# A change to a kernel

A Trainium2 kernel in raw Bass. Each change is traced through the code before it is run; then its result is given, and at the end why.

## The inputs

From the reference program:

~~~python
kernel_name = 'mk_decoder_postln_d1_seqx_r8_96b1c9'
~~~

The reference program's inputs, by name, type and shape:

~~~text
x: float32 [8, 128, 512]
ctx_1024: float32 [8, 128, 128]
mask_SxS2_ff0: float32 [128, 128]
L0_attn_attn_qkvw: float32 [512, 1536]
L0_attn_attn_qkvb: float32 [1536]
L0_attn_attn_ow: float32 [512, 512]
L0_attn_attn_ob: float32 [512]
L0_ffn_weight: float32 [512, 512]
L0_ffn_bias: float32 [512]
L0_ffn_gate_w: float32 [8, 512]
L0_ffn_in_channel_scale: float32 [8, 512]
L0_ffn_out_channel_scale: float32 [8, 512]
~~~

## The kernel

This version passes the check below. Parts that the changes do not touch are left out, as marked.

~~~python
from contextlib import ExitStack
import concourse.bass as bass
from concourse import mybir
F32 = mybir.dt.float32
F32R = mybir.dt.float32r
BF16 = mybir.dt.bfloat16
ALU = mybir.AluOpType
ACT = mybir.ActivationFunctionType
AX = mybir.AxisListType
P = 128
B = 8
GB = 2
NG = B // GB
TOK = GB * P
H = 512
KT = H // P
HEADS = 32
HD = H // HEADS
KVH = 8
HT = P // HD
E = 8
NPART = 3
SR = 6 * HD
SM = SR + NPART
VW = 32
NP = 2
EPS = 1e-5
LOWEST = -3.0e38
QBLK = 3 * H
# ... lines 30 to 54 left out
    def before(self, i, unit):
        lag = self.slot[unit][1]
        if isinstance(i, int):
            return self.count[unit, i + lag]
        base, per = self.count[unit, 1], self.count[unit, 2] - self.count[unit, 1]
        return i * per + (base + (lag - 1) * per)
    def bank(self, *name):
        return self.slot[name][0]
    def wait_full(self, eng, i, *name):
        eng.wait_ge(self.full[self.bank(*name)], self.before(i, name) + 1)
    def wait_emptied(self, eng, i, *name):
        eng.wait_ge(self.empty[self.bank(*name)], self.before(i, name) + 1)
    def wait_free(self, eng, i, *name):
        n = self.before(i, name)
        if not isinstance(n, int) or n > 0:
            eng.wait_ge(self.empty[self.bank(*name)], n)
    def is_full(self, *name):
        return self.full[self.bank(*name)], 1
    def is_empty(self, *name):
        return self.empty[self.bank(*name)], 1
NOT_IN_RING = ("xb", "lc", "n1", "n2", "n3")
ORDER_C = [("small",)] + [("swt", k) for k in range(4)]
def schedule():
    s = []
    def a(name, *idx, lag=0):
        s.append(("A", lag, name, *idx))
    def b(name, *idx):
        s.append(("B", 1, name, *idx))
# ... lines 83 to 85 left out
    b("xt", 0); b("ctx")
    a("op", 1, lag=1)
    a("q", 1)
    a("n1", 1, lag=1)
    a("v", 0)
    b("xt", 1)
    a("xb")
    a("q", 2)
    a("q", 3)
    for g in range(8):
        b("s", 0, g)
        if g == 3:
            a("v", 1)
    a("lc")
    for g in range(8):
        b("s", 1, g)
        if g == 3:
            b("mt", 0)
    beside = {
        (0, 1): lambda: b("mt", 1),
        (1, 1): lambda: b("ot", 0, 0), (1, 2): lambda: b("ot", 0, 1), (1, 3): lambda: a("mt", 0), (1, 4): lambda: b("n2", 0),
    }
    for j in range(3):
        a("s", 0, j)
    for q in range(GB):
        for j in range(HT):
            n = q * HT + j + 3
# ... lines 113 to 115 left out
            if j >= 1:
                b("pv", q, j - 1)
            if (q, j) in beside:
                beside[q, j]()
        b("pv", q, HT - 1)
    beside = {
        (0, 0): [("B", "ot", 1, 0)], (0, 1): [("B", "ot", 1, 1)], (0, 2): [("A", "mt", 1)],
        (0, 3): [("B", "n2", 1)],
        (0, 5): [("B", "cx", 0)], (0, 6): [("B", "cx", 1)], (0, 7): [("B", "rl")],
        (1, 0): [("A", "ot", 0, 0)], (1, 1): [("A", "ot", 0, 1), ("B", "rt")],
        (1, 3): [("A", "ct", 0)], (1, 4): [("B", "rr")],
        (1, 5): [("A", "op", 0)], (1, 6): [("B", "is", 0)], (1, 7): [("B", "is", 1)],
    }
# ... lines 129 to 131 left out
            if j >= 1:
                a("pv", q, j - 1)
            for th, *name in beside.get((q, j), []):
                (a if th == "A" else b)(*name)
        a("pv", q, HT - 1)
    a("n1", 0)
    b("os", 0)
    b("ff", 0)
    a("ot", 1, 0)
    a("ot", 1, 1)
    b("os", 1)
    b("ff", 1)
    b("n3", 0)
    b("n3", 1)
    return s
def first_turn():
    s = [x for x in schedule() if x[1] == 0]
    def insert(at, steps):
        k = s.index(at)
        s[k:k] = [("C", 0, *x) for x in steps]
    insert(("A", 0, "q", 0), [("small",)])
    insert(("A", 0, "q", 2), [("mask",), ("ow",)])
    insert(("A", 0, "s", 0, 0), [("sign",)])
    insert(("A", 0, "s", 1, 0), [("swt", 0), ("swt", 1)])
    insert(("A", 0, "st", 0, 0), [("swt", 2), ("swt", 3), ("scales",)])
    return s
def all_turns():
    return [(0, first_turn())] + [(t, schedule()) for t in range(1, NG)] + [(NG, [x for x in schedule() if x[1] == 1])]
def full_order(thread):
    return [tuple(x[2:]) for x in schedule() if x[0] == thread and x[2] not in NOT_IN_RING + ("pv",)]
def decoder_layer(nc, x, ctx_1024, mask, qkvw, qkvb, ow, ob, fw, fb, gate_w, in_cs, out_cs, out, scr_q, scr_k, scr_x, scr_c):
    es = ExitStack()
    with es:
        def sb(name, shape, dt):
            return es.enter_context(nc.sbuf_tensor(name, shape, dt))
        def sem(name):
            return es.enter_context(nc.semaphore(name))
# ... lines 169 to 183 left out
        idf = sb("idf", [P, P], F32)
# ... lines 185 to 190 left out
        xb = sb("xb", [P, GB, H], F32)
        xH = sb("xH", [P, KT, TOK], F32R)
        xL = sb("xL", [P, KT, TOK], F32R)
        qs = sb("qs", [P, HT, KT, TOK], BF16)
        ks = sb("ks", [P, HT, KT, TOK], BF16)
        qp = sb("qp", [P, NPART, KT, TOK], BF16)
        kp = sb("kp", [P, NPART, KT, TOK], BF16)
# ... lines 198 to 203 left out
        mra = sb("mra", [NPART * HEADS, GB, P], BF16)
# ... lines 205 to 207 left out
        rda = sb("rda", [P, HEADS], F32)
        x1 = sb("x1", [P, GB, H], F32)
        sta = sb("sta", [P, 6], F32)
        mva = sb("mva", [P, GB, 2], F32)
        rsa = sb("rsa", [P, GB, 2], F32)
        c_in = sb("c_in", [P, GB, P], F32)
        c_perm = sb("c_perm", [P, GB, P], F32)
        qx = sb("qx", [P, GB, HT, KT, P], BF16)
        kx = sb("kx", [P, KVH, TOK], BF16)
        cp = sb("cp", [P, NPART, TOK], BF16)
        rc = sb("rc", [P, TOK], F32)
        wide_b = sb("wide_b", [P, 2, H], F32)
        vx = sb("vx", [P, GB, KVH, VW], F32)
        pb = sb("pb", [P, NP, H], F32)
        nmb = sb("nmb", [P, GB, HEADS], F32)
        npb = sb("npb", [P, GB, NPART, HEADS], BF16)
        nrb = sb("nrb", [P, 2, HEADS], F32)
        mrb = sb("mrb", [NPART * HEADS, GB, P], BF16)
# ... lines 226 to 233 left out
        sl = sb("sl", [P, GB], F32)
        rl = sb("rl", [P, GB], F32)
        rt = sb("rt", [P, GB, E], F32)
        rtH = sb("rtH", [P, GB, E], F32R)
        rts = sb("rts", [P, GB, 4, E], F32)
        rT = sb("rT", [4 * E, TOK], F32R)
        osb = sb("osb", [P, H], F32)
        def at(name, shape, dt, host, skip=0):
            return nc.alloc_sbuf_tensor_at(name, shape, dt, offset=nc.lookup_mloc(host).addr + skip)
        KB = 1024
        wraw = at("wraw", [P, KT, QBLK], F32, qs)
        oraw = at("oraw", [P, KT, H], F32, qx)
        fraw = at("fraw", [P, KT, H], F32, qx, 8 * KB)
        sgn = at("sgn", [P, KT, H], BF16, kx)
        icr = at("icr", [4 * E, H], F32, pb)
        ocr = at("ocr", [4 * E, H], F32, pb, 2 * KB)
        cshi = at("cshi", [4 * E, H], F32R, wide_b)
        cslo = at("cslo", [4 * E, H], F32, wide_b, 2 * KB)
        graw = at("graw", [E, H], F32, x2)
        braw = at("braw", [2 * KT, P], F32, x2, 2 * KB)
        bperm = at("bperm", [2 * KT, P], F32, x2, 3 * KB)
# ... lines 255 to 258 left out
        bank_a = [es.enter_context(nc.psum_tensor(f"bank_a{k}", [P, H], F32)) for k in range(4)]
        bank_b = [es.enter_context(nc.psum_tensor(f"bank_b{k}", [P, H], F32)) for k in range(4)]
        turns = all_turns()
        ra = Ring("A", [sem(f"full_a{k}") for k in range(4)], [sem(f"empty_a{k}") for k in range(4)], turns)
        rb = Ring("B", [sem(f"full_b{k}") for k in range(4)], [sem(f"empty_b{k}") for k in range(4)], turns)
        def pa_bank(*name):
            return bank_a[ra.bank(*name)]
        def pb_bank(*name):
            return bank_b[rb.bank(*name)]
        ld_small, ld_mask, ld_ow, ld_fw, ld_cs = (sem(n) for n in ("ld_small", "ld_mask", "ld_ow", "ld_fw", "ld_cs"))
# ... lines 269 to 271 left out
        ow_high, ow_low, signs, masks = sem("ow_high"), sem("ow_low"), sem("signs"), sem("masks")
        scale_step, scales, ones_a, ones_b, picks = sem("scale_step"), sem("scales"), sem("ones_a"), sem("ones_b"), sem("picks")
        ident_step, ones_row, rows_a, rows_b = sem("ident_step"), sem("ones_row"), sem("rows_a"), sem("rows_b")
        x_loaded, xb_made, xh_made = sem("x_loaded"), sem("xb_made"), sem("xh_made")
        a_first, a_second, a_third = sem("a_first"), sem("a_second"), sem("a_third")
        q_stored, k_stored, q_stacked, k_stacked = sem("q_stored"), sem("k_stored"), sem("q_stacked"), sem("k_stacked")
        max_split_a, max_parts_a, max_stacked_a = sem("max_split_a"), sem("max_parts_a"), sem("max_stacked_a")
        pv_a, recip_a, ch_made = sem("pv_a"), sem("recip_a"), sem("ch_made")
        ln_a, rstd_step_a, rstd_a, x1_made = sem("ln_a"), sem("rstd_step_a"), sem("rstd_a"), sem("x1_made")
        c_loaded, c_permuted, vx_made = sem("c_loaded"), sem("c_permuted"), sem("vx_made")
        bias_permuted = sem("bias_permuted")
        b_first, b_second, b_third = sem("b_first"), sem("b_second"), sem("b_third")
        c_first, c_second, c_third = sem("c_first"), sem("c_second"), sem("c_third")
        x_stored, c_stored, x_stacked, c_stacked = sem("x_stored"), sem("c_stored"), sem("x_stacked"), sem("c_stacked")
        max_split_b, max_parts_b, max_stacked_b = sem("max_split_b"), sem("max_parts_b"), sem("max_stacked_b")
        pv_b, recip_b = sem("pv_b"), sem("recip_b")
        ln_b, rstd_step_b, rstd_b, x2_made, x2_biased = sem("ln_b"), sem("rstd_step_b"), sem("rstd_b"), sem("x2_made"), sem("x2_biased")
        top_made, exp_made, route_step, route_made = sem("top_made"), sem("exp_made"), sem("route_step"), sem("route_made")
        zh_made, zl_made, y_made, out_stored = sem("zh_made"), sem("zl_made"), sem("y_made"), sem("out_stored")
        def permuted(ap):
            return ap.rearrange("p (h d) -> p d h", d=HD)
        def by_head(ap):
            return ap.rearrange("p (m h d) -> p m h d", m=KT, d=HD)
        def tile_permuted(ap):
            return ap.rearrange("p (m d h) -> p m h d", m=KT, d=HD)
        def tokens(b):
            return slice(b * P, (b + 1) * P)
        def w_views(dst, src, kt, blk):
            to, of = dst[:, kt, blk * H:(blk + 1) * H], src[:, kt, blk * H:(blk + 1) * H]
            if blk == 2:
                return to, of
            return to.rearrange("p (m d h) -> p m d h", m=KT, d=HD), of.rearrange("p (m h d) -> p m d h", m=KT, d=HD)
        block = es.enter_context(nc.Block())
        @block.sync
        def _(sp):
            def load_x(i):
                sp.dma_start(x_in[:], x[GB * i:GB * (i + 1)].rearrange("b p f -> p b f")).then_inc(x_loaded, 16)
            def load_c(i):
                sp.dma_start(c_in[:], ctx_1024[GB * i:GB * (i + 1)].rearrange("b p f -> p b f")).then_inc(c_loaded, 16)
            def stack(dst, scratch, lows_first, done):
                n = 2 if lows_first else 0
                for row, first, last in ((0, 0, NPART), (3, n // 2, n // 2 + 2), (5, n, n + 1)):
                    src = scratch[first * HD:last * HD]
                    sp.dma_start(dst[row * HD:(row + last - first) * HD], src).then_inc(done, 16)
            load_x(0)
            wv = qkvw.rearrange("(kt p) n -> p kt n", p=P)
# ... lines 318 to 322 left out
            sp.dma_start(oraw[:], ow.rearrange("(kt p) n -> p kt n", p=P)).then_inc(ld_ow, 16)
            sp.dma_start(fraw[:], fw.rearrange("(ot p) n -> p ot n", p=P)).then_inc(ld_fw, 16)
            for t, steps in turns:
                for thread, lag, *step in steps:
                    i = ib = t - lag
                    name = step[0]
                    if thread == "B" and name == "xt":
                        b = step[1]
                        sp.wait_ge(b_third, GB * ib + b + 1)
                        part = slice(b * H, (b + 1) * H)
                        sp.dma_start(scr_x[ib].rearrange("(c d) h f -> (d h) c f", d=HD)[:, :, part],
                                     kp[:].rearrange("p c m t -> p c (m t)")[:, :, part]).then_inc(x_stored, 16)
                        sp.wait_ge(x_stored, 16 * (GB * ib + b + 1))
                        if ib > 0:
                            rb.wait_full(sp, ib - 1, "ff", 1)
                        stack(qx[:, b].rearrange("r h m t -> r h (m t)"), scr_x[ib][:, :, part], True, x_stacked)
                    elif thread == "B" and name == "ctx":
                        sp.wait_ge(c_third, ib + 1)
                        sp.dma_start(scr_c[ib].rearrange("(c d) h f -> (d h) c f", d=HD), cp[:]).then_inc(c_stored, 16)
                        sp.wait_ge(c_stored, 16 * (ib + 1))
                        stack(kx[:], scr_c[ib], False, c_stacked)
                    elif thread == "A" and step == ["q", 1]:
# ... lines 345 to 349 left out
                    elif thread == "A" and step == ["q", 3]:
                        sp.wait_ge(a_third, 4 * i + 4)
                        sp.dma_start(scr_k[i].rearrange("(c d) h f -> (d h) c f", d=HD),
                                     kp[:].rearrange("p c m t -> p c (m t)")).then_inc(k_stored, 16)
                        sp.wait_ge(k_stored, 16 * (i + 1))
                        stack(ks[:].rearrange("r h m t -> r h (m t)"), scr_k[i], False, k_stacked)
                    elif thread == "A" and name == "xb":
                        if i < NG - 1:
                            ra.wait_full(sp, i, "xt", 1)
                            sp.wait_ge(xb_made, GB * (i + 1))
                            load_x(i + 1)
                    elif name == "mt":
                        b = step[1]
                        k, src, dst, done, ring = (i, mra, qs, max_stacked_a, ra) if thread == "A" else (ib, mrb, qx, max_stacked_b, rb)
                        ring.wait_emptied(sp, k, "mt", b)
                        for c in range(NPART):
                            row = dst[SR + c:SR + c + 1, :, :, tokens(b)] if thread == "A" else dst[SR + c:SR + c + 1, b]
                            sp.dma_start(row.rearrange("r h m t -> r (h m) t"),
                                         src[c * HEADS:(c + 1) * HEADS, b, :]).then_inc(done, 16)
                    elif thread == "A" and name == "lc":
                        if i > 0:
                            rb.wait_full(sp, i - 1, "ctx")
                            sp.wait_ge(vx_made, GB * i)
                        load_c(i)
                    elif thread == "C" and name == "ow":
                        sp.wait_ge(ones_row, 1)
                        sp.wait_ge(w_low, 3 * KT)
                        sp.dma_start(ks[SR:SM].rearrange("r h m t -> r (h m) t"),
                                     one_row[:].rearrange("r (o t) -> r o t", o=1).broadcast_to([NPART, HT * KT, TOK])).then_inc(rows_a, 16)
                    elif thread == "C" and step == ["swt", 3]:
                        rb.wait_full(sp, 0, "swt", 3)
                        sp.dma_start(kx[SR:SM], one_row[:].rearrange("r (o t) -> r o t", o=1).broadcast_to([NPART, KVH, TOK])).then_inc(rows_b, 16)
                    elif thread == "B" and name == "n3":
                        b = step[1]
# ... lines 384 to 387 left out
        def _(pool):
            n = 0
            pool.memset(idf[:], 0.0).then_inc(ident_step, 1)
            pool.wait_ge(ident_step, 1)
            pool.affine_select(out=idf[:], in_=idf[:], compare_op=ALU.not_equal, fill=1.0, base=0,
# ... lines 393 to 404 left out
            def split_max(i, b, ring, nm, np_, nr, steps_done, parts_done):
                base = 3 * (GB * i + b)
                ring.wait_emptied(pool, i, "s", b, HT - 1)
                pool.tensor_copy(np_[:, b, 0, :], nm[:, b, :]).then_inc(steps_done, 1)
                pool.wait_ge(steps_done, base + 1)
                pool.tensor_tensor(nr[:, 0, :], nm[:, b, :], np_[:, b, 0, :], ALU.subtract).then_inc(steps_done, 1)
                pool.wait_ge(steps_done, base + 2)
                pool.tensor_copy(np_[:, b, 1, :], nr[:, 0, :]).then_inc(steps_done, 1)
                pool.wait_ge(steps_done, base + 3)
                pool.tensor_tensor(np_[:, b, 2, :], nr[:, 0, :], np_[:, b, 1, :], ALU.subtract).then_inc(parts_done, 1)
            def rstd(n, mv, rs, stats, step_done, done):
                pool.wait_ge(stats, 3 * n + 3)
                pool.tensor_scalar(rs[:, 0:1], mv[:, 1:2], EPS, None, ALU.add).then_inc(step_done, 1)
                pool.wait_ge(step_done, n + 1)
                pool.tensor_tensor(rs[:, 1:2], rs[:, 0:1], half[:, 0:1], ALU.pow).then_inc(done, 1)
            for t, steps in turns:
                for thread, lag, *step in steps:
                    i = ib = t - lag
                    name = step[0]
                    if thread == "A" and name == "xb":
# ... lines 425 to 429 left out
                        for b in range(GB):
                            pool.tensor_tensor(xb[:, b, :], x_in[:, b, :], obias[:], ALU.add).then_inc(xb_made, 1)
                    elif thread == "A" and name == "q":
                        j = step[1]
# ... lines 434 to 436 left out
                        pool.tensor_tensor(part[:, 2 * slot:2 * slot + 2, :], wide_a[:, j % 2].rearrange("p (m t) -> p m t", m=2),
                                           mid, ALU.subtract).then_inc(a_third, 1)
                    elif thread == "A" and name == "mt":
                        split_max(i, step[1], ra, nma, npa, nra, max_split_a, max_parts_a)
                    elif thread == "A" and name == "op":
                        rstd(GB * i + step[1], mva[:, step[1]], rsa[:, step[1]], ln_a, rstd_step_a, rstd_a)
                    elif thread == "B" and name == "xt":
                        u = step[1]
                        if u == 0:
                            pool.wait_ge(c_loaded, 16 * (ib + 1))
                            for b in range(GB):
                                pool.tensor_copy(c_perm[:, b, :].rearrange("p (d g) -> p d g", d=HD), permuted(c_in[:, b, :])).then_inc(c_permuted, 1)
                        pool.wait_ge(b_second, GB * ib + u + 1)
                        pool.tensor_tensor(kp[:, 0, 2 * u:2 * u + 2, :], wide_b[:, u].rearrange("p (m t) -> p m t", m=2),
                                           kp[:, 1, 2 * u:2 * u + 2, :], ALU.subtract).then_inc(b_third, 1)
                    elif thread == "B" and name == "ctx":
                        pool.wait_ge(c_second, ib + 1)
                        pool.tensor_tensor(cp[:, 2, :], rc[:], cp[:, 1, :], ALU.subtract).then_inc(c_third, 1)
                        pool.wait_ge(c_loaded, 16 * (ib + 1))
                        if ib > 0:
                            pool.wait_ge(pv_b, GB * KVH * ib)
                        for b in range(GB):
                            pool.tensor_copy(vx[:, b, :, 0:HD], c_in[:, b, :].rearrange("p (g d) -> p g d", d=HD)).then_inc(vx_made, 1)
                    elif thread == "B" and name == "mt":
                        split_max(ib, step[1], rb, nmb, npb, nrb, max_split_b, max_parts_b)
                    elif thread == "B" and name == "ot" and step[2] == 1:
                        rstd(2 * GB * ib + step[1], mvb[:, step[1]], rsb[:, step[1]], ln_b, rstd_step_b, rstd_b)
                    elif thread == "B" and step == ["cx", 1]:
                        rb.wait_full(pool, ib, "cx", 1)
# ... lines 466 to 469 left out
                    elif thread == "B" and name == "is":
                        u = step[1]
                        pool.wait_ge(zh_made, 2 * ib + u + 1)
                        pool.tensor_tensor(zL[:, 2 * u:2 * u + 2, :], zf[:, 2 * u:2 * u + 2, :],
                                           zH[:, 2 * u:2 * u + 2, :].bitcast(F32), ALU.subtract).then_inc(zl_made, 1)
                    elif thread == "B" and name == "ff":
                        rstd(2 * GB * ib + GB + step[1], mvb[:, step[1]], rsb[:, step[1]], ln_b, rstd_step_b, rstd_b)
                    elif thread == "C" and name == "ow":
                        pool.wait_ge(ow_high, KT)
                        for kt in range(KT):
                            pool.tensor_tensor(owL[:, kt, :], oraw[:, kt, :], owH[:, kt, :].bitcast(F32), ALU.subtract).then_inc(ow_low, 1)
        @block.scalar
        def _(act):
# ... lines 483 to 489 left out
            for blk in range(3):
                act.wait_ge(ld_w[blk], 16)
                for kt in range(KT):
                    act.activation(*w_views(wH, wraw, kt, blk), ACT.Copy).then_inc(w_high, 1)
            for t, steps in turns:
                for thread, lag, *step in steps:
                    i = ib = t - lag
                    name = step[0]
                    if thread == "A" and name == "xt":
                        u = step[1]
                        ra.wait_full(act, i, *step)
                        act.activation(xH[:, 2 * u:2 * u + 2, :], pa_bank(*step)[:].rearrange("p (m t) -> p m t", m=2), ACT.Copy).then_inc(xh_made, 1)
                    elif thread == "A" and name == "q":
                        j = step[1]
                        dst, slot, stored = (qp[:, 2], j, q_stored) if j < 2 else (kp[:, 0], j - 2, k_stored)
                        ra.wait_full(act, i, *step)
                        if i == 0 and j == 0:
                            rb.wait_emptied(act, 0, "small")
                        if i > 0:
                            act.wait_ge(stored, 16 * i)
                            if j >= 2:
                                act.wait_ge(x_stored, 16 * GB * i)
                        for m in range(2):
                            last = act.activation(dst[:, 2 * slot + m, :], pa_bank(*step)[:, m * TOK:(m + 1) * TOK], ACT.Identity,
                                                  bias=bqk[:, 2 * j + m:2 * j + m + 1])
                        last.then_inc(a_first, 1)
                    elif name == "st":
                        b, j = step[1:]
                        k, ring, bank, pr, pv, scale = ((i, ra, pa_bank, pa, pv_a, HD ** -0.5) if thread == "A"
                                                        else (ib, rb, pb_bank, pb, pv_b, 1.0))
                        n = (GB * k + b) * HT + j
                        ring.wait_full(act, k, *step)
                        if n >= NP:
                            act.wait_ge(pv, n - NP + 1)
                        if thread == "B" and n == 0:
                            act.wait_ge(scales, 2)
                        act.activation(pr[:, n % NP, :], bank(*step)[:], ACT.Exp, scale=scale).then_inc(*ring.is_empty(*step))
                    elif name == "pv" and step[2] % 4 == 3:
                        b, u = step[1], step[2] // 4
                        k, ring, bank, wide, pv = (i, ra, pa_bank, wide_a, pv_a) if thread == "A" else (ib, rb, pb_bank, wide_b, pv_b)
                        act.wait_ge(pv, (GB * k + b) * HT + 4 * u + 4)
                        act.activation(wide[:, u, :], bank("pv", b, u)[:], ACT.Copy).then_inc(*ring.is_empty("pv", b, u))
                    elif thread == "A" and name == "ct":
                        ra.wait_full(act, i, *step)
                        act.activation(cH[:], pa_bank(*step)[:].rearrange("p (k t) -> p k t", k=KT), ACT.Copy).then_inc(ch_made, 1)
                    elif thread == "B" and name == "xt":
                        u = step[1]
                        rb.wait_full(act, ib, *step)
                        act.wait_ge(k_stored, 16 * (ib + 1))
                        act.activation(kp[:, 2, 2 * u:2 * u + 2, :], pb_bank(*step)[:].rearrange("p (m t) -> p m t", m=2), ACT.Copy,
                                       scale=HD ** -0.5).then_inc(b_first, 1)
                    elif thread == "B" and name == "ctx":
                        rb.wait_full(act, ib, *step)
                        if ib > 0:
                            act.wait_ge(c_stored, 16 * ib)
                        act.activation(cp[:, 0, :], pb_bank(*step)[:, 0:TOK], ACT.Copy).then_inc(c_first, 1)
                    elif thread == "B" and name == "cx":
                        u = step[1]
                        rb.wait_full(act, ib, *step)
                        act.activation(x2T[:, 2 * u:2 * u + 2, :], pb_bank(*step)[:].rearrange("p (m t) -> p m t", m=2), ACT.Copy).then_inc(*rb.is_empty(*step))
                    elif thread == "B" and name == "rl":
                        rb.wait_full(act, ib, *step)
                        act.activation(lg[:], pb_bank(*step)[0:E, 0:TOK], ACT.Copy).then_inc(*rb.is_empty(*step))
                    elif thread == "B" and name == "rt":
                        act.wait_ge(top_made, ib + 1)
# ... lines 555 to 557 left out
                    elif thread == "B" and name == "rr":
                        rb.wait_full(act, ib, *step)
                        act.activation(rT[:], pb_bank(*step)[0:4 * E, 0:TOK], ACT.Copy).then_inc(*rb.is_empty(*step))
                    elif thread == "B" and name == "is":
                        u = step[1]
# ... lines 563 to 579 left out
        def _(dve):
# ... lines 581 to 588 left out
            def deviations(n, v, b):
                dve.wait_ge(ln_b, 3 * n + 1)
                dve.bn_stats(stb[:], v).then_inc(ln_b, 1)
                dve.wait_ge(ln_b, 3 * n + 2)
                dve.bn_aggr(mvb[:, b], stb[:]).then_inc(ln_b, 1)
            def normalise(n, v, b, done):
                dve.wait_ge(rstd_b, n + 1)
                dve.tensor_scalar(v, v, mvb[:, b, 0:1], rsb[:, b, 1:2], ALU.subtract, ALU.mult).then_inc(done, 1)
            for t, steps in turns:
                for thread, lag, *step in steps:
# ... lines 599 to 636 left out
                    elif thread == "A" and name == "ot":
# ... lines 638 to 643 left out
                        dve.tensor_tensor(cx[:].rearrange("p (c u s d) -> p u s c d", c=KT, u=2, d=HD)[:, u], v[:, :, :, 0:HD],
                                          rd.broadcast_to([P, 4, 4, HD]), ALU.mult).then_inc(*ra.is_empty(*step))
                    elif thread == "A" and name == "ct":
                        dve.wait_ge(ch_made, GB * i + step[1] + 1)
                        dve.tensor_tensor(cL[:], pa_bank(*step)[:].rearrange("p (k t) -> p k t", k=KT), cH[:].bitcast(F32),
                                          ALU.subtract).then_inc(*ra.is_empty(*step))
                    elif thread == "A" and name == "op":
                        b = step[1]
                        n = GB * i + b
                        ra.wait_full(dve, i, *step)
                        dve.wait_ge(xb_made, n + 1)
                        dve.tensor_tensor(tile_permuted(x1[:, b, :]), by_head(pa_bank(*step)[:]), by_head(xb[:, b, :]), ALU.add).then_inc(*ra.is_empty(*step))
                        ra.wait_emptied(dve, i, *step)
                        dve.bn_stats(sta[:], x1[:, b, :]).then_inc(ln_a, 1)
                        dve.wait_ge(ln_a, 3 * n + 1)
                        dve.bn_aggr(mva[:, b], sta[:]).then_inc(ln_a, 2)
                    elif thread == "A" and name == "n1":
                        b = step[1]
                        dve.wait_ge(rstd_a, GB * i + b + 1)
                        dve.tensor_scalar(x1[:, b, :], x1[:, b, :], mva[:, b, 0:1], rsa[:, b, 1:2], ALU.subtract, ALU.mult).then_inc(x1_made, 1)
                    elif thread == "B" and name == "xt":
                        u = step[1]
                        dve.wait_ge(b_first, 2 * ib + u + 1)
                        v = wide_b[:, u].rearrange("p (m t) -> p m t", m=2)
                        dve.scalar_tensor_tensor(wide_b[:, u], pb_bank(*step)[:], HD ** -0.5, kp[:, 2, 2 * u:2 * u + 2, :].rearrange("p m t -> p (m t)"),
                                                 ALU.mult, ALU.subtract).then_inc(*rb.is_empty(*step))
                        rb.wait_emptied(dve, ib, *step)
                        dve.tensor_copy(kp[:, 1, 2 * u:2 * u + 2, :], v).then_inc(b_second, 1)
                    elif thread == "B" and name == "ctx":
                        dve.wait_ge(c_first, ib + 1)
                        dve.tensor_tensor(rc[:], pb_bank(*step)[:, 0:TOK], cp[:, 0, :], ALU.subtract).then_inc(*rb.is_empty(*step))
                        rb.wait_emptied(dve, ib, *step)
                        dve.tensor_copy(cp[:, 1, :], rc[:]).then_inc(c_second, 1)
                    elif thread == "B" and name == "s":
                        b, g = step[1:]
# ... lines 679 to 683 left out
                        elif g == 0:
                            dve.wait_ge(b_third, GB * (ib + 1))
                        for r in range(4):
                            col = (4 * (g % 2) + r) * KT + g // 2
# ... lines 688 to 776 left out
        def _(pe):
            def three(dst, left, right, start=True):
                (lh, ll), (rh, rl_) = left, right
                pe.matmul(dst, lh, rh, start=start, stop=False)
                pe.matmul(dst, lh, rl_, start=False, stop=False)
                return pe.matmul(dst, ll, rh, start=False, stop=False)
            def project(dst, lefts, rights):
                for kt in range(KT):
                    (lh, ll), (rh, rl_) = lefts(kt), rights(kt)
                    pe.matmul(dst, lh, rh, start=kt == 0, stop=False)
                    pe.matmul(dst, lh, rl_, start=False, stop=False)
                    last = pe.matmul(dst, ll, rh, start=False, stop=kt == KT - 1)
                return last
            for t, steps in turns:
                for thread, lag, *step in steps:
# ... lines 792 to 822 left out
                    elif thread == "A" and name == "v":
# ... lines 824 to 826 left out
                        project(dst[:], lambda kt: (xH[:, kt, tokens(b)], xL[:, kt, tokens(b)]),
                                lambda kt: (wH[:, kt, 2 * H:3 * H], wL[:, kt, 2 * H:3 * H])).then_inc(*ra.is_full(*step))
                    elif thread == "A" and name == "s":
                        b, j = step[1:]
# ... lines 831 to 836 left out
                    elif name == "mt":
                        b = step[1]
                        k, ring, parts, done = (i, ra, npa, max_parts_a) if thread == "A" else (ib, rb, npb, max_parts_b)
                        if i == 0:
                            pe.wait_ge(idents, 2)
                        pe.wait_ge(done, GB * k + b + 1)
                        pe.transpose(dst[0:NPART * HEADS, 0:P // 2].bitcast(BF16), parts[:, b].rearrange("p c h -> p (c h)"), idb[:]).then_inc(*ring.is_full(*step))
                    elif thread == "A" and name == "st":
                        b, j = step[1:]
                        if j == 0:
                            pe.wait_ge(max_stacked_a, 48 * (GB * i + b + 1))
                            if i == 0:
                                pe.wait_ge(rows_a, 16)
                        for m in range(KT):
                            last = pe.matmul(dst[:, m * P:(m + 1) * P], ks[0:SM, j, m, tokens(b)], qs[0:SM, j, m, tokens(b)], start=True, stop=True)
                        last.then_inc(*ra.is_full(*step))
                    elif thread == "A" and name == "pv":
# ... lines 854 to 865 left out
                    elif name == "ot":
                        b, u = step[1:]
                        k, ring, wide = (i, ra, wide_a) if thread == "A" else (ib, rb, wide_b)
                        ring.wait_emptied(pe, k, "pv", b, u)
                        for s in range(4):
                            last = pe.transpose(dst[:, s * P:(s + 1) * P], wide[:, u, s * P:(s + 1) * P], idf[:])
                        last.then_inc(*ring.is_full(*step))
                    elif thread == "A" and name == "ct":
                        b = step[1]
                        ra.wait_emptied(pe, i, "ot", b, 0)
                        ra.wait_emptied(pe, i, "ot", b, 1)
                        for kt in range(KT):
                            last = pe.transpose(dst[:, kt * P:(kt + 1) * P], cx[:, kt * P:(kt + 1) * P], idf[:])
                        last.then_inc(*ra.is_full(*step))
                    elif thread == "A" and name == "op":
# ... lines 881 to 884 left out
                        project(dst[:], lambda kt: (cH[:, kt, :], cL[:, kt, :]),
                                lambda kt: (owH[:, kt, :], owL[:, kt, :])).then_inc(*ra.is_full(*step))
                    elif thread == "B" and name == "xt":
                        b = step[1]
                        pe.wait_ge(x1_made, GB * ib + b + 1)
                        for kt in range(KT):
                            last = pe.transpose(dst[:, kt * P:(kt + 1) * P], x1[:, b, kt * P:(kt + 1) * P], idf[:])
                        last.then_inc(*rb.is_full(*step))
                    elif thread == "B" and name == "ctx":
                        pe.wait_ge(c_permuted, GB * (ib + 1))
                        for b in range(GB):
                            last = pe.transpose(dst[:, tokens(b)], c_perm[:, b, :], idf[:])
                        last.then_inc(*rb.is_full(*step))
                    elif thread == "B" and name == "s":
                        b, g = step[1:]
                        if g == 0:
                            pe.wait_ge(x_stacked, 48 * (GB * ib + b + 1))
                        if b == 0 and g == 0:
                            pe.wait_ge(c_stacked, 48 * (ib + 1))
                        for r in range(4):
                            last = pe.matmul(dst[:, r * P:(r + 1) * P], qx[0:SR, b, 4 * (g % 2) + r, g // 2, :], kx[0:SR, g, tokens(b)],
                                             start=True, stop=True)
                        last.then_inc(*rb.is_full(*step))
                    elif thread == "B" and name == "st":
                        b, g = step[1:]
                        if g == 0:
                            pe.wait_ge(max_stacked_b, 48 * (GB * ib + b + 1))
                            if ib == 0:
                                pe.wait_ge(rows_b, 16)
                                pe.wait_ge(masks, 3)
                        d4 = dst[:].rearrange("p (r t) -> p r t", r=4)
                        pe.matmul(d4, mH[:], idr[:], start=True, stop=False)
                        pe.matmul(d4, mL[:], idr[:], start=False, stop=False)
                        a = 4 * (g % 2)
                        pe.matmul(d4, kx[0:SM, g, tokens(b)], qx[0:SM, b, a:a + 4, g // 2, :], start=False, stop=True).then_inc(*rb.is_full(*step))
                    elif thread == "B" and name == "pv":
                        b, g = step[1:]
# ... lines 922 to 928 left out
                        c = g % 4
                        pe.matmul(dst[c * VW:(c + 1) * VW, :], vx[:, b, g, :], pb[:, n % NP, :], start=True, stop=True).then_inc(pv_b, 1)
                    elif thread == "B" and name == "cx":
                        u = step[1]
# ... lines 933 to 990 left out
_INS = ["x", "ctx_1024", "mask_SxS2_ff0", "L0_attn_attn_qkvw", "L0_attn_attn_qkvb", "L0_attn_attn_ow", "L0_attn_attn_ob",
        "L0_ffn_weight", "L0_ffn_bias", "L0_ffn_gate_w", "L0_ffn_in_channel_scale", "L0_ffn_out_channel_scale"]
def kernel(**inputs):
# ... lines 994 to 999 left out
    for name in _INS:
        a = _np.ascontiguousarray(inputs[name])
        arrays[f"in_{name}_dram"] = a
        args.append(nc.dram_tensor(f"in_{name}_dram", a.shape, _mybir.dt.from_np(a.dtype), kind="ExternalInput").ap())
    args.append(nc.dram_tensor("out_0_dram", (B, P, H), F32, kind="ExternalOutput").ap())
    for name, heads, cols in (("scr_q", HT, KT * TOK), ("scr_k", HT, KT * TOK), ("scr_x", HT, KT * TOK), ("scr_c", KVH, TOK)):
        args.append(nc.dram_tensor(name, (NG, NPART * HD, heads, cols), BF16, kind="Internal").ap())
# ... lines 1007 to 1010 left out
~~~

## The check

Each version is built for the chip and then run in the instruction-level simulator with its race detector on. The run must end, and the outputs must be finite and agree with the reference within bounds. A version can fail by a data race, a semaphore race, a deadlock, NaN or inf, wrong values, a read of memory that it has not written, or a refusal by the build. The simulator fills memory that was never written with NaN and refuses most reads of bytes that still belong to an earlier tile.

## Change 1, to the kernel above

~~~diff
--- before.py
+++ after.py
@@ -89,9 +89,9 @@
     a("n1", 1, lag=1)
     a("v", 0)
     b("xt", 1)
-    a("xb")
     a("q", 2)
     a("q", 3)
+    a("xb")
     for g in range(8):
         b("s", 0, g)
         if g == 3:
@@ -103,7 +103,8 @@
             b("mt", 0)
     beside = {
         (0, 1): lambda: b("mt", 1),
-        (1, 1): lambda: b("ot", 0, 0), (1, 2): lambda: b("ot", 0, 1), (1, 3): lambda: a("mt", 0), (1, 4): lambda: b("n2", 0),
+        (0, 7): lambda: a("mt", 0),
+        (1, 1): lambda: b("ot", 0, 0), (1, 2): lambda: b("ot", 0, 1), (1, 4): lambda: b("n2", 0), (1, 7): lambda: a("mt", 1),
     }
     for j in range(3):
         a("s", 0, j)
@@ -119,7 +120,7 @@
                 beside[q, j]()
         b("pv", q, HT - 1)
     beside = {
-        (0, 0): [("B", "ot", 1, 0)], (0, 1): [("B", "ot", 1, 1)], (0, 2): [("A", "mt", 1)],
+        (0, 0): [("B", "ot", 1, 0)], (0, 1): [("B", "ot", 1, 1)],
         (0, 3): [("B", "n2", 1)],
         (0, 5): [("B", "cx", 0)], (0, 6): [("B", "cx", 1)], (0, 7): [("B", "rl")],
         (1, 0): [("A", "ot", 0, 0)], (1, 1): [("A", "ot", 0, 1), ("B", "rt")],
@@ -211,7 +212,7 @@
         mva = sb("mva", [P, GB, 2], F32)
         rsa = sb("rsa", [P, GB, 2], F32)
         c_in = sb("c_in", [P, GB, P], F32)
-        c_perm = sb("c_perm", [P, GB, P], F32)
+        xp = sb("xp", [P, NPART, GB * KT * P], BF16)
         qx = sb("qx", [P, GB, HT, KT, P], BF16)
         kx = sb("kx", [P, KVH, TOK], BF16)
         cp = sb("cp", [P, NPART, TOK], BF16)
@@ -237,7 +238,6 @@
         rtH = sb("rtH", [P, GB, E], F32R)
         rts = sb("rts", [P, GB, 4, E], F32)
         rT = sb("rT", [4 * E, TOK], F32R)
-        osb = sb("osb", [P, H], F32)
         def at(name, shape, dt, host, skip=0):
             return nc.alloc_sbuf_tensor_at(name, shape, dt, offset=nc.lookup_mloc(host).addr + skip)
         KB = 1024
@@ -245,6 +245,7 @@
         oraw = at("oraw", [P, KT, H], F32, qx)
         fraw = at("fraw", [P, KT, H], F32, qx, 8 * KB)
         sgn = at("sgn", [P, KT, H], BF16, kx)
+        osb = at("osb", [P, H], F32, pb)
         icr = at("icr", [4 * E, H], F32, pb)
         ocr = at("ocr", [4 * E, H], F32, pb, 2 * KB)
         cshi = at("cshi", [4 * E, H], F32R, wide_b)
@@ -331,7 +332,7 @@
                         sp.wait_ge(b_third, GB * ib + b + 1)
                         part = slice(b * H, (b + 1) * H)
                         sp.dma_start(scr_x[ib].rearrange("(c d) h f -> (d h) c f", d=HD)[:, :, part],
-                                     kp[:].rearrange("p c m t -> p c (m t)")[:, :, part]).then_inc(x_stored, 16)
+                                     xp[:, :, part]).then_inc(x_stored, 16)
                         sp.wait_ge(x_stored, 16 * (GB * ib + b + 1))
                         if ib > 0:
                             rb.wait_full(sp, ib - 1, "ff", 1)
@@ -442,13 +443,9 @@
                         rstd(GB * i + step[1], mva[:, step[1]], rsa[:, step[1]], ln_a, rstd_step_a, rstd_a)
                     elif thread == "B" and name == "xt":
                         u = step[1]
-                        if u == 0:
-                            pool.wait_ge(c_loaded, 16 * (ib + 1))
-                            for b in range(GB):
-                                pool.tensor_copy(c_perm[:, b, :].rearrange("p (d g) -> p d g", d=HD), permuted(c_in[:, b, :])).then_inc(c_permuted, 1)
                         pool.wait_ge(b_second, GB * ib + u + 1)
-                        pool.tensor_tensor(kp[:, 0, 2 * u:2 * u + 2, :], wide_b[:, u].rearrange("p (m t) -> p m t", m=2),
-                                           kp[:, 1, 2 * u:2 * u + 2, :], ALU.subtract).then_inc(b_third, 1)
+                        own = slice(u * H, (u + 1) * H)
+                        pool.tensor_tensor(xp[:, 0, own], wide_b[:, u], xp[:, 1, own], ALU.subtract).then_inc(b_third, 1)
                     elif thread == "B" and name == "ctx":
                         pool.wait_ge(c_second, ib + 1)
                         pool.tensor_tensor(cp[:, 2, :], rc[:], cp[:, 1, :], ALU.subtract).then_inc(c_third, 1)
@@ -507,8 +504,6 @@
                             rb.wait_emptied(act, 0, "small")
                         if i > 0:
                             act.wait_ge(stored, 16 * i)
-                            if j >= 2:
-                                act.wait_ge(x_stored, 16 * GB * i)
                         for m in range(2):
                             last = act.activation(dst[:, 2 * slot + m, :], pa_bank(*step)[:, m * TOK:(m + 1) * TOK], ACT.Identity,
                                                   bias=bqk[:, 2 * j + m:2 * j + m + 1])
@@ -535,8 +530,9 @@
                     elif thread == "B" and name == "xt":
                         u = step[1]
                         rb.wait_full(act, ib, *step)
-                        act.wait_ge(k_stored, 16 * (ib + 1))
-                        act.activation(kp[:, 2, 2 * u:2 * u + 2, :], pb_bank(*step)[:].rearrange("p (m t) -> p m t", m=2), ACT.Copy,
+                        if ib > 0:
+                            act.wait_ge(x_stored, 16 * (GB * (ib - 1) + u + 1))
+                        act.activation(xp[:, 2, u * H:(u + 1) * H], pb_bank(*step)[:], ACT.Copy,
                                        scale=HD ** -0.5).then_inc(b_first, 1)
                     elif thread == "B" and name == "ctx":
                         rb.wait_full(act, ib, *step)
@@ -664,11 +660,10 @@
                     elif thread == "B" and name == "xt":
                         u = step[1]
                         dve.wait_ge(b_first, 2 * ib + u + 1)
-                        v = wide_b[:, u].rearrange("p (m t) -> p m t", m=2)
-                        dve.scalar_tensor_tensor(wide_b[:, u], pb_bank(*step)[:], HD ** -0.5, kp[:, 2, 2 * u:2 * u + 2, :].rearrange("p m t -> p (m t)"),
+                        dve.scalar_tensor_tensor(wide_b[:, u], pb_bank(*step)[:], HD ** -0.5, xp[:, 2, u * H:(u + 1) * H],
                                                  ALU.mult, ALU.subtract).then_inc(*rb.is_empty(*step))
                         rb.wait_emptied(dve, ib, *step)
-                        dve.tensor_copy(kp[:, 1, 2 * u:2 * u + 2, :], v).then_inc(b_second, 1)
+                        dve.tensor_copy(xp[:, 1, u * H:(u + 1) * H], wide_b[:, u]).then_inc(b_second, 1)
                     elif thread == "B" and name == "ctx":
                         dve.wait_ge(c_first, ib + 1)
                         dve.tensor_tensor(rc[:], pb_bank(*step)[:, 0:TOK], cp[:, 0, :], ALU.subtract).then_inc(*rb.is_empty(*step))
@@ -891,9 +886,9 @@
                             last = pe.transpose(dst[:, kt * P:(kt + 1) * P], x1[:, b, kt * P:(kt + 1) * P], idf[:])
                         last.then_inc(*rb.is_full(*step))
                     elif thread == "B" and name == "ctx":
-                        pe.wait_ge(c_permuted, GB * (ib + 1))
+                        pe.wait_ge(c_loaded, 16 * (ib + 1))
                         for b in range(GB):
-                            last = pe.transpose(dst[:, tokens(b)], c_perm[:, b, :], idf[:])
+                            last = pe.transpose(dst[:, tokens(b)], permuted(c_in[:, b, :]), idf[:])
                         last.then_inc(*rb.is_full(*step))
                     elif thread == "B" and name == "s":
                         b, g = step[1:]
~~~

### Trace

1. The diff, hunk by hunk.
- `schedule`: `a("xb")` moves from before `q 2` to after `q 3`.
- First `beside`: A `mt 0` moves from (1,3) to (0,7), and A `mt 1` enters at (1,7). The second `beside` loses `mt 1` at (0,2). This touches the A ring order, `mra`, `qs` rows SR..SM and `max_stacked_a`.
- Buffers: `c_perm` goes and `xp` [P,3,1024] BF16 comes. `osb` changes from its own allocation to an overlay on `pb`.
- SP: the `scr_x` store reads `xp[:, :, part]`.
- Pool `xt`: the `c_perm` copies and their `c_loaded` wait go; slot 0 of `xp` is written.
- ACT `q`: the `x_stored` wait goes. ACT `xt`: the `k_stored` wait becomes an `x_stored` wait; slot 2 of `xp` is written.
- DVE `xt`: reads `xp` slot 2 and writes slot 1.
- PE `ctx`: waits on `c_loaded` and transposes `permuted(c_in[:, b, :])`.

2. Moved `xb`. SP quotes `ra.wait_full(sp, i, "xt", 1)`, `xb_made`, then `load_x(i + 1)`. Can SP now block something that the x load needs? SP at `q 3` waits `a_third` at 4i+4, which comes from Pool's `q` work, before Pool's `xb`. In turn 0 the C `ow` step now precedes Pool's `xb`; it waits `ow_high`, which depends on the load `ld_ow` and ACT's work, not visibly on `xb_made`. The printed consumer of `xb` is DVE `op`, with `dve.wait_ge(xb_made, n + 1)`. `op 0` comes late in the turn, `op 1` in the next. Pool's overwrite of `xb` in turn i now sits further behind `op 1` of i-1. Pool's own lines before the add (425 to 429) are left out. No cycle appears in the printed lines.

3. Moved A `mt`. The first loop issues `s` for n = q*8+j+3. At (0,7) n is 10, so s(0,7), n = 7, was issued at (0,4). At (1,7) n would be 18; s(1,7), n = 15, was issued at (1,4). Pool's `ring.wait_emptied(pool, i, "s", b, HT - 1)` therefore waits on units earlier in the same order. Pool then raises `max_parts_a`, PE transposes, and SP waits `mt` emptied before its three DMAs (48). A `st` of b=1 waits 48*(2i+2), met from the earlier position.

Could an early `mt 1` overwrite `qs` rows 96..98 still being read? They hold tokens(1), last read by `st` of the previous turn. PE finishes matmuls in program order, as the Trainium skill's tensor engine page states, so the fullness of this `mt` implies those reads ended.

Does Pool at (0,7) hold back DVE's `n2` at (1,4)? Its wait needs only DVE's earlier `s`; no cycle. `full_order` derives the ring from the same schedule. The ring's `__init__` is left out, so bank numbers cannot be listed, but `wait_free` uses counts taken from that order.

4. `xp` life cycle. Widths: `u*H` to `(u+1)*H` is 512 columns, two m-groups of 256, the same flattened columns as `kp[:, c, 2u:2u+2, :]`. Turn ib, half u:
- ACT writes slot 2 and raises `b_first` to 2ib+u+1.
- DVE waits that, subtracts into `wide_b`, waits its own empty count, copies slot 1 and raises `b_second`.
- Pool waits 2ib+u+1 and writes slot 0, raising `b_third`.
- SP waits `b_third`, then stores all three.

All three slots are written before the first store. BF16 outputs in SBUF from these engines are ordinary, and Pool touches only SBUF.

5. Reuse of `xp`. ACT waits `16 * (GB * (ib - 1) + u + 1)`. For ib=1: u=0 gives 16, u=1 gives 32; for ib=3: 80 and 96. Could 16 be met by increments of two stores together? The Trainium skill's DMA page warns of this for DMAs sharing a semaphore. SP closes it: `sp.wait_ge(x_stored, 16 * (GB * ib + b + 1))` stands between one store and the next, so only one is in flight. DVE and Pool writes follow through `b_first` and `b_second`.

6. `kp` after the removals. Is any `kp` reader left that only `x_stored` protected? The x store no longer reads `kp`, and its one printed store is `scr_k`, guarded by `act.wait_ge(stored, 16 * i)`. The dropped `k_stored` wait in ACT `xt` protected `kp` from being overwritten before that store; `xt` no longer writes it.

`wide_b` might have leaned on the old waits. DVE's write follows ACT, which follows `xt` full from PE, after PE's earlier `ot` transposes. That chain remains.

7. `c_in` read by PE. Writer: `load_c(i)` at A `lc` of turn i, +16. Reader: B `ctx` with ib=i in turn i+1, behind `pe.wait_ge(c_loaded, 16 * (ib + 1))`: 16 at ib=0, 64 at ib=3. Does the next load overwrite it early? SP at `lc` does `rb.wait_full(sp, i - 1, "ctx")`, whose increment sits on the last transpose, and `vx_made` ≥ 2i covers Pool's copies. Pool's own `ctx` branch still waits `c_loaded`. The only printed wait on `c_permuted` left with its producer.

8. Values and legality of that operand. The old copy laid `c_perm` out as (d g) from `permuted`, "p (h d) -> p d h" with d=16, h=8. The new view gives the same 128 columns in the same order: 16 steps of 1, then 8 steps of 16. Dim 0 is still the partition row, so the SBUF page's rule on partitions holds, and two free dims fit the four-dimension pattern.

Does the builder accept a three-dim input to `transpose`? Every other printed transpose passes a flat [P, n] view, and `parts` is flattened explicitly. `matmul` here accepts multi-dim views: `qx[0:SR, b, ..., :]` indexes flat, but `qx[0:SM, b, a:a + 4, g // 2, :]` is three-dim as a moving operand and `d4` as an output. For the transposed input the Trainium skill does not say. This stays a real doubt.

9. `osb` over `pb`. `osb` is 512*4 = 2 KiB, exactly `pb[:, 0]`. Its users are left out. By name and position they sit in `os`/`ff`. Before: slot 0 last holds n=14 of the turn, read by `pv(1,6)`. PE issues `os` after that in B order, so anything written from a full `os` bank follows that read. After: the next write to slot 0 is `st(0,0)` of the following turn.

Can it pass an `osb` read in `ff 1`? Between them the B ring takes `xt`, `ctx`, sixteen `s` and `mt`, and DVE's and ACT's parts in them are later on their FIFO queues. ACT waits `st` full, which follows DVE emptying the `s` banks, which follows DVE's earlier `ff`. The setup overlays `icr` and `ocr` end before turn 1's use: ACT's first exp waits `scales` ≥ 2, and `os` follows it. If a DMA read `osb` the unseen lines would matter; nothing printed shows that.

10. Space. `xp` adds 6 KiB, `c_perm` frees 1 KiB and `osb` 2 KiB: net +3 KiB. The total cannot be formed because many allocations are left out. The overlays keep their hosts: `oraw` plus `fraw` fill the 16 KiB of `qx`, `sgn` the 4 KiB of `kx`.

11. Weighing. No printed ordering fails. The riskiest new access is PE's direct read of `c_in`, closed against overwriting by `rb.wait_full(sp, i - 1, "ctx")`. What remains is a build refusal, for the strided transpose input or for space, and unseen `osb` lines. The forecast is a pass, with refusal by the build as the main alternative.

Verdict before the run: it passes the check (chance of passing: 77 in 100).

### Result

The version was refused by the build.

~~~text
AssertionError: matmul: the stationary operand (lhsT) lowers to [[256, 128], [1, 16], [16, 8]], which must be a [K, M] pattern with exactly one free dimension (got 3 dims including the partition dim); slice or rearrange lhsT so its free dims merge (the compiler back end: "RHS AP can only have one free dimension")
  line 1002, in kernel: decoder_layer(nc, *args)
  line 771, in decoder_layer: @block.tensor
  line 891, in _: last = pe.transpose(dst[:, tokens(b)], permuted(c_in[:, b, :]), idf[:])
~~~

## Trying a fix

Step 8 left this as its doubt: `permuted(c_in[:, b, :])` has free dims [1, 16] and [16, 8] behind partition pair [256, 128], while `lhsT` allows one. The permutation needs a flat copy again; `rc` can hold it. Separately, step 3's early `mt 1` needs ordered `max_stacked_a` increments.

~~~diff
--- before.py
+++ after.py
@@ -364,4 +364,6 @@
                         k, src, dst, done, ring = (i, mra, qs, max_stacked_a, ra) if thread == "A" else (ib, mrb, qx, max_stacked_b, rb)
                         ring.wait_emptied(sp, k, "mt", b)
+                        if b > 0:
+                            sp.wait_ge(done, 48 * (GB * k + b))
                         for c in range(NPART):
                             row = dst[SR + c:SR + c + 1, :, :, tokens(b)] if thread == "A" else dst[SR + c:SR + c + 1, b]
@@ -444,4 +446,8 @@
                     elif thread == "B" and name == "xt":
                         u = step[1]
+                        if u == 0:
+                            pool.wait_ge(c_loaded, 16 * (ib + 1))
+                            for b in range(GB):
+                                pool.tensor_copy(rc[:, tokens(b)].rearrange("p (d g) -> p d g", d=HD), permuted(c_in[:, b, :])).then_inc(c_permuted, 1)
                         pool.wait_ge(b_second, GB * ib + u + 1)
                         own = slice(u * H, (u + 1) * H)
@@ -887,7 +893,7 @@
                         last.then_inc(*rb.is_full(*step))
                     elif thread == "B" and name == "ctx":
-                        pe.wait_ge(c_loaded, 16 * (ib + 1))
+                        pe.wait_ge(c_permuted, GB * (ib + 1))
                         for b in range(GB):
-                            last = pe.transpose(dst[:, tokens(b)], permuted(c_in[:, b, :]), idf[:])
+                            last = pe.transpose(dst[:, tokens(b)], rc[:, tokens(b)], idf[:])
                         last.then_inc(*rb.is_full(*step))
                     elif thread == "B" and name == "s":
~~~

Each transpose now reads 128 flat columns. `rc` adds no space: Pool rewrites it after the previous `c_third`, and DVE writes it after `c_first`, which follows the transposes. Moved `mt 1` could raise `max_stacked_a` before PE's `st` wait for `mt 0`; SP's new wait at 48 * (GB * k + 1) orders those increments and needs only issued DMAs. The unprinted `osb` users remain the main risk, so a pass is likelier than not. Chance of passing: 77 in 100.

The patched version passed the check.

The pass confirms that a flat stationary slice builds and that `rc` can carry the copy. It does not prove the `mt` wait, which no run tested alone, and the patched version was not run on a chip. The patch cures the refusal. It gives up PE's direct read of `c_in`, and SP holds `mt 1` until `mt 0` is stacked, in thread B too, where the change moved no `mt` step. `x_stacked` differs: nothing holds SP's second `stack` behind PE's wait for the first, but SP waits on `c_stored` and `x_stored` between the two. No run reported it.

## Why change 1 failed

The rule comes from the message: the stationary operand of a matmul, DoubleRow apart, may have one free dimension. A PE transpose falls under it because, as the Trainium skill's TensorE page says, it is a matmul with `out = in.T @ identity`, so the data is stationary. Before the change, Pool's copy into `c_perm` gave PE that shape.

The second rule concerns a wait for a count of DMA increments: an increment it does not count must be ordered after the wait or after the increments it counts. `mt 1` used to stand behind `st(0,0)`, and so behind the wait.

On a chip. The build refuses this version, so no program exists and nothing reaches a chip.

The trace in hindsight. Step 8 asked the right question, "Does the builder accept a three-dim input to `transpose`?", but did not settle which operand the input is, although the formula `out = in.T @ identity` beside `lhsT.T @ rhs` settles it. It weighed `qx[0:SM, b, a:a + 4, g // 2, :]`, a moving operand, and `d4`, an output. Its earlier remark that "two free dims fit the four-dimension pattern" was no support either. Every printed stationary operand whose shape can be read, such as `ks[0:SM, j, m, tokens(b)]` and `kx[0:SM, g, tokens(b)]`, has one free dimension. Step 11 named the refusal but still forecast a pass.

Step 3 checked only the b=1 wait on `max_stacked_a`. With `mt 1` moved ahead of `st(0,0)`, increments from both groups of three DMAs can make up the 48*(2i+1) that b=0 waits for. So step 11's "No printed ordering fails" was false. Step 5 had applied that very warning to `x_stored`. In the patched version SP waits for the first group before it issues the second. No run showed this race: the build stopped first, and the patched version already had the wait.

To carry over. When a change hands a rearranged view to a PE transpose as its data, or to a matmul as `lhsT`, treat that view as the stationary operand and work out its steps and counts. If its free dimensions do not merge into one, the build refuses it, the 3D pattern of an FP8 DoubleRow matmul apart.
